# Last output tile of each half built in the shift buffer, with the two x/output slots swapped between halves so the next half's loads start earlier

A Trainium2 kernel in raw Bass, reviewed for correctness before it was run.

## The reference

~~~python
import numpy as np
import jax
import jax.numpy as jnp
def _softmax(x, axis=-1):
    return jax.nn.softmax(x, axis=axis)
def _gelu(x):
    return jax.nn.gelu(x, approximate=True)
def _silu(x):
    return jax.nn.silu(x)
def _sigmoid(x):
    return jax.nn.sigmoid(x)
def _layernorm(x, axis=-1, eps=1e-05):
    m = jnp.mean(x, axis=axis, keepdims=True)
    v = jnp.var(x, axis=axis, keepdims=True)
    return (x - m) / jnp.sqrt(v + eps)
def _scatter_add(tgt, idx, src, axis=0):
    return tgt.at[idx].add(src)
def _segment_sum(src, seg, n):
    return jax.ops.segment_sum(src, seg, n)
kernel_name = 'mk_rec_standalone_d1_rec_r8_756f7b'
def setup_inputs(seed: int=0):
    np.random.seed(seed)
    _w = jnp.asarray
    def _rec_inputs():
        import jax
        import jax.numpy as jnp
        _rk = jax.random.key(seed)
        r_x = -7.10856e-05 + 0.999911 * jax.random.normal(jax.random.fold_in(_rk, 1), (512, 512, 64), jnp.float32)
        return r_x
    r_x = _rec_inputs()
    def _L0_rec_setup():
        import jax, jax.numpy as jnp
        import numpy as np
        B, DIM, C = (256, 512, 64)
        INTER = DIM // 4
        EPS = 1e-05
        key = jax.random.key(seed)
        ks = jax.random.split(key, 14)
        def n(k, shape, scale=0.05):
            return jax.random.normal(k, shape, dtype=jnp.float32) * scale
        return {'x': jax.random.normal(ks[0], (B, DIM, C), dtype=jnp.float32), 'W1': n(ks[1], (C, INTER, DIM)), 'b1': n(ks[2], (C, INTER)), 'g1': 1.0 + n(ks[3], (C, INTER)), 'be1': n(ks[4], (C, INTER)), 'm1': n(ks[5], (C, INTER)), 'v1': jax.random.uniform(ks[6], (C, INTER), dtype=jnp.float32, minval=0.5, maxval=1.5), 'W2': n(ks[7], (C, DIM, INTER)), 'b2': n(ks[8], (C, DIM)), 'g2': 1.0 + n(ks[9], (C, DIM)), 'be2': n(ks[10], (C, DIM)), 'm2': n(ks[11], (C, DIM)), 'v2': jax.random.uniform(ks[12], (C, DIM), dtype=jnp.float32, minval=0.5, maxval=1.5)}
    _L0_rec_all = _L0_rec_setup()
    _L0_rec_in = {k: v for k, v in _L0_rec_all.items() if k in ('W1', 'b1', 'g1', 'be1', 'm1', 'v1', 'W2', 'b2', 'g2', 'be2', 'm2', 'v2')}
    del _L0_rec_all
    return {'r_x': r_x, 'L0_rec_W1': _L0_rec_in['W1'], 'L0_rec_b1': _L0_rec_in['b1'], 'L0_rec_g1': _L0_rec_in['g1'], 'L0_rec_be1': _L0_rec_in['be1'], 'L0_rec_m1': _L0_rec_in['m1'], 'L0_rec_v1': _L0_rec_in['v1'], 'L0_rec_W2': _L0_rec_in['W2'], 'L0_rec_b2': _L0_rec_in['b2'], 'L0_rec_g2': _L0_rec_in['g2'], 'L0_rec_be2': _L0_rec_in['be2'], 'L0_rec_m2': _L0_rec_in['m2'], 'L0_rec_v2': _L0_rec_in['v2']}
def reference(r_x, L0_rec_W1, L0_rec_b1, L0_rec_g1, L0_rec_be1, L0_rec_m1, L0_rec_v1, L0_rec_W2, L0_rec_b2, L0_rec_g2, L0_rec_be2, L0_rec_m2, L0_rec_v2):
    import jax
    import jax.numpy as jnp
    def _L0_rec_ref(x, W1, b1, g1, be1, m1, v1, W2, b2, g2, be2, m2, v2):
        import jax, jax.numpy as jnp
        import numpy as np
        B, DIM, C = (256, 512, 64)
        INTER = DIM // 4
        EPS = 1e-05
        h = jnp.einsum('bdc,cid->bci', x, W1) + b1[None]
        h = (h - m1[None]) * (g1[None] * jax.lax.rsqrt(v1 + EPS)[None]) + be1[None]
        h = jax.nn.relu(h)
        y = jnp.einsum('bci,cdi->bcd', h, W2) + b2[None]
        y = (y - m2[None]) * (g2[None] * jax.lax.rsqrt(v2 + EPS)[None]) + be2[None]
        w = jax.nn.sigmoid(jnp.transpose(y, (0, 2, 1)))
        return w
    y = _L0_rec_ref(r_x, L0_rec_W1, L0_rec_b1, L0_rec_g1, L0_rec_be1, L0_rec_m1, L0_rec_v1, L0_rec_W2, L0_rec_b2, L0_rec_g2, L0_rec_be2, L0_rec_m2, L0_rec_v2)
    return y
_drawn_inputs = setup_inputs
def setup_inputs(seed=0):
    import zlib
    import numpy as np
    out = dict(_drawn_inputs(seed))
    spreads = {}
    factors = {'L0_rec_b1': 5.659,
     'L0_rec_g1': 4.965,
     'L0_rec_be1': 5.899,
     'L0_rec_m1': 5.697,
     'L0_rec_g2': 200.0,
     'L0_rec_be2': 24.268,
     'L0_rec_v2': 21.836}
    for name, (base, spread) in spreads.items():
        noise = np.random.default_rng([zlib.crc32(name.encode()), seed]).standard_normal(out[name].shape)
        drawn = base * np.exp(spread * noise) if base else spread * noise
        out[name] = jnp.asarray(drawn.astype(out[name].dtype))
    for name, factor in factors.items():
        out[name] = (out[name] * factor).astype(out[name].dtype)
    return out
~~~

## The kernel before

This version passed the check below.

~~~python
import concourse.bass as bass
from concourse import mybir
from contextlib import ExitStack
def squeeze_expand_gate_kernel(nc, x, W1, b1, g1, be1, m1, v1, W2, b2, g2, be2, m2, v2, out):
    fp32, bf16 = mybir.dt.float32, mybir.dt.bfloat16
    ALU = mybir.AluOpType
    ACT = mybir.ActivationFunctionType
    P = nc.NUM_PARTITIONS
    EPS = 1e-5
    B, D, C = x.shape
    I = W1.shape[1]
    assert I == P and D % P == 0
    HALVES = 2
    TILES = B // (HALVES * P)
    CHUNKS = D // P
    BANK = 512
    GC = BANK // P
    GROUPS = C // GC
    LAST_T, LAST_J, LAST_G = TILES - 1, CHUNKS - 1, GROUPS - 1
    assert TILES == 2
    LOT = 2
    LOTS = GROUPS // LOT
    RAW = 4
    PIECES = 4
    LEAD = (LOT, RAW * LOT)
    PAIRS = C // 2
    PARTS = 3
    MM_BANKS = 4
    N_PHASE = CHUNKS * TILES * GROUPS
    N_ITEMS = CHUNKS * GROUPS
    with ExitStack() as ctx:
        def sb(name, shape, dt=fp32):
            return ctx.enter_context(nc.sbuf_tensor(name, shape, dt))
        def sem(name):
            return ctx.enter_context(nc.semaphore(name))
        h = sb("h", [P, C, TILES * P])
        wt = sb("wt", [P, C * P])
        wt_c = wt[:, :].rearrange("p (c n) -> p c n", c=C)
        spread = sb("spread", [P, C * P])
        shifts = spread[:, :].rearrange("p (g d c) -> p g d c", g=GROUPS, c=GC)
        slots = [sb(f"slot{t}", [P, P, C]) for t in range(TILES)]
        turned = [sb(f"turned{s}", [P, GC, P]) for s in range(2)]
        raw = [sb(f"raw{s}", [P, LOT * GC, P]) for s in range(RAW)]
        ident = sb("ident", [P, P])
        ones_at = sb("ones_at", [PARTS * PAIRS, PAIRS], bf16)
        s1t = sb("s1t", [P, C])
        t1t = sb("t1t", [P, C])
        s2t = sb("s2t", [P, CHUNKS, PAIRS, 2])
        t2p = sb("t2p", [PARTS * PAIRS, 2, D], bf16)
        R1, R2 = C, PARTS * PAIRS
        E2 = 2 * D
        tmp1 = h[:, C - 4:C, :].rearrange("p c b -> p (c b)")
        assert 7 * I <= 4 * TILES * P and 7 * E2 + E2 // 2 <= C * P
        prm1 = [tmp1[0:R1, k * I:(k + 1) * I] for k in range(7)]
        prm2 = [spread[0:R2, k * E2:(k + 1) * E2] for k in range(7)]
        part_bf = spread[0:R2, 7 * E2:7 * E2 + E2 // 2].bitcast(bf16)
        scale1, shift1, scale2 = prm1[1], prm1[0], prm2[1]
        psum = [ctx.enter_context(nc.psum_tensor(f"bank{k}", [P, BANK], fp32)) for k in range(8)]
        mm_bank = psum[0:MM_BANKS]
        turn_bank = psum[4:6]
        prep_bank1, spread_bank1 = [psum[6]], [psum[7]]
        prep_bank2, spread_bank2 = [psum[6], psum[4]], [psum[7], psum[5]]
        prep_bank0 = [psum[6], psum[7]]
        ident_made = sem("ident_made")
        params_loaded = [sem(f"params{k}_loaded") for k in (1, 2)]
        dve_step = sem("dve_step")
        root_asked = sem("root_asked")
        root_done = sem("root_done")
        bn1_worked = sem("bn1_worked")
        bn2_worked = sem("bn2_worked")
        bn_turned = sem("bn_turned")
        bn1_ready = sem("bn1_ready")
        bn2_ready = sem("bn2_ready")
        x_loaded = [sem(f"x_loaded{t}") for t in range(TILES)]
        raw_loaded = [sem(f"raw_loaded{s}") for s in range(RAW)]
        raw_scaled = sem("raw_scaled")
        turn_made = sem("turn_made")
        turn_copied = sem("turn_copied")
        prep_made = sem("prep_made")
        prep_copied = sem("prep_copied")
        spread_made = sem("spread_made")
        spread_copied = sem("spread_copied")
        group_made = sem("group_made")
        group_taken = sem("group_taken")
        relu_done = sem("relu_done")
        sigm_done = sem("sigm_done")
        stored = [[sem(f"stored{t}_{p}") for p in range(PIECES)] for t in range(TILES)]
        def products(half, phase, j, t, g):
            return (TILES * GROUPS) * j + (N_PHASE * (2 * half + phase) + t * GROUPS + g + 1)
        def turns(half, j, t, g):
            return (TILES * GROUPS) * j + (N_PHASE * half + t * GROUPS + g + 1)
        def items(half, phase, j, g):
            return GROUPS * j + (N_ITEMS * (2 * half + phase) + g + 1)
        def lots(half, phase, j, q):
            return LOTS * j + (N_ITEMS // LOT * (2 * half + phase) + q + 1)
        def spreads(half, j, g):
            return GROUPS * j + (N_ITEMS * half + g + 1)
        layer1, layer2 = (b1, g1, be1, m1, v1), (b2, g2, be2, m2, v2)
        block = ctx.enter_context(nc.Block())
        @block.sync
        def _(sp):
            def load_x(half, j, t, p):
                n = P // PIECES
                row = (half * TILES + t) * P
                sp.dma_start(slots[t][:, p * n:(p + 1) * n, :],
                             x[row:row + P, bass.ds(j * P + p * n, n), :]).then_inc(x_loaded[t], 16)
            def load_lot(half, phase, j, q):
                if type(j) is int and lots(half, phase, j, q) > RAW or type(j) is not int:
                    sp.wait_ge(prep_made, items(half, phase, j, LOT * (q - RAW) + LOT - 1))
                c = slice(q * LOT * GC, (q + 1) * LOT * GC)
                src = (W1[c, :, bass.ts(j, P)].rearrange("c i d -> i c d") if phase == 0 else
                       W2[c, bass.ts(j, P), :].rearrange("c d i -> d c i"))
                sp.dma_start(raw[q % RAW][:, :, :], src).then_inc(raw_loaded[q % RAW], 16)
            load_x(0, 0, 0, 0)
            for k in range(3, 5):
                sp.dma_start(prm1[k], layer1[k]).then_inc(params_loaded[0], 16)
            load_lot(0, 0, 0, 0)
            for p in range(1, PIECES):
                load_x(0, 0, 0, p)
            for q in range(1, LOTS - 2):
                load_lot(0, 0, 0, q)
            for p in range(PIECES):
                if p >= PIECES - 2:
                    load_lot(0, 0, 0, LOTS - PIECES + p)
                load_x(0, 0, LAST_T, p)
            for k in range(5):
                pairs = layer2[k].rearrange("(c two) d -> c (two d)", two=2)
                for part in range(PARTS):
                    sp.dma_start(prm2[k][part * PAIRS:(part + 1) * PAIRS], pairs).then_inc(params_loaded[1], 16)
            for half in range(HALVES):
                with sp.Fori(0, LAST_J) as j:
                    for q in range(RAW):
                        load_lot(half, 0, j + 1, q)
                    sp.wait_ge(turn_made, turns(half, j, 0, LAST_G))
                    for p in range(PIECES):
                        load_x(half, j + 1, 0, p)
                        load_lot(half, 0, j + 1, RAW + p)
                    sp.wait_ge(turn_made, turns(half, j, LAST_T, LAST_G))
                    for p in range(PIECES):
                        load_x(half, j + 1, LAST_T, p)
                with sp.Fori(0, CHUNKS) as k:
                    for q in range(LOTS):
                        load_lot(half, 1, k, q)
                if half < HALVES - 1:
                    for t in range(TILES):
                        for q in range(t * RAW, (t + 1) * RAW):
                            load_lot(half + 1, 0, 0, q)
                        for p in range(PIECES):
                            sp.wait_ge(stored[t][p], 16 * CHUNKS * (half + 1))
                            load_x(half + 1, 0, t, p)
        @block.gpsimd
        def _(pool):
            nc.gpsimd.memset(ident[:, :], 0.0).then_inc(ident_made, 1)
            pool.wait_ge(ident_made, 1)
            nc.gpsimd.affine_select(out=ident[:, :], in_=ident[:, :], compare_op=ALU.not_equal, fill=1.0,
                                    base=0, pattern=[[-1, P]], channel_multiplier=1).then_inc(ident_made, 1)
            def scale_lot(half, phase, j, q, scales):
                use = (LOTS // RAW) * (CHUNKS * (2 * half + phase)) + q // RAW + 1
                pool.wait_ge(raw_loaded[q % RAW], (16 * LOTS // RAW) * j + 16 * use)
                r = raw[q % RAW][:, :, :]
                nc.gpsimd.tensor_tensor(r, r, scales.unsqueeze(2).to_broadcast([P, LOT * GC, P]),
                                        ALU.mult).then_inc(raw_scaled, 1)
            pool.wait_ge(bn1_ready, 1)
            for half in range(HALVES):
                with pool.Fori(0, CHUNKS) as j:
                    for q in range(LOTS):
                        scale_lot(half, 0, j, q, s1t[:, q * LOT * GC:(q + 1) * LOT * GC])
                if half == 0:
                    pool.wait_ge(bn2_ready, 1)
                for k in range(CHUNKS):
                    for q in range(LOTS):
                        scale_lot(half, 1, k, q, s2t[:, k, :, :].rearrange("p c two -> p (c two)")
                                  [:, q * LOT * GC:(q + 1) * LOT * GC])
        @block.tensor
        def _(pe):
            def turn(half, j, t, g):
                if g == 0:
                    tiles = 16 * PIECES * (CHUNKS * half + 1)
                    pe.wait_ge(x_loaded[t], (16 * PIECES) * j + tiles)
                for c in range(GC):
                    tr = nc.tensor.transpose(turn_bank[g % 2][:, c * P:(c + 1) * P],
                                             slots[t][:, :, g * GC + c], ident[:, :])
                tr.then_inc(turn_made, 1)
            def prep(half, phase, j, g, banks):
                if g % LOT == 0:
                    pe.wait_ge(raw_scaled, lots(half, phase, j, g // LOT))
                if type(j) is not int or items(half, phase, j, g) > len(banks):
                    pe.wait_ge(prep_copied, items(half, phase, j, g - len(banks)))
                for c in range(GC):
                    tr = nc.tensor.transpose(banks[g % len(banks)][:, c * P:(c + 1) * P],
                                             raw[g // LOT % RAW][:, g % LOT * GC + c, :], ident[:, :])
                tr.then_inc(prep_made, 1)
            def spread_shifts(half, k, g, banks):
                if type(k) is not int or spreads(half, k, g) > len(banks):
                    pe.wait_ge(spread_copied, spreads(half, k, g - len(banks)))
                for n in range(GC // 2):
                    pair = g * GC // 2 + n
                    mm = nc.tensor.matmul(banks[g % len(banks)][:, n * 2 * P:(n + 1) * 2 * P],
                                          ones_at[:, pair:pair + 1].to_broadcast([R2, P]),
                                          t2p[:, :, bass.ts(k, P)], start=True, stop=True)
                mm.then_inc(spread_made, 1)
            def squeeze_tile(half, j, t, turn_next, between):
                for g in range(GROUPS):
                    if g < LAST_G:
                        turn(half, j, t, g + 1)
                    else:
                        turn_next()
                    pe.wait_ge(turn_copied, turns(half, j, t, g))
                    if t == 0:
                        pe.wait_ge(prep_copied, items(half, 0, j, g))
                    pe.wait_ge(group_taken, products(half, 0, j, t, g))
                    for c in range(GC):
                        mm = nc.tensor.matmul(mm_bank[g % MM_BANKS][:, c * P:(c + 1) * P],
                                              wt_c[:, g * GC + c, :], turned[g % 2][:, c, :],
                                              start=True, stop=True)
                    mm.then_inc(group_made, 1)
                    between(g)
            def expand_tile(half, k, t, between):
                pe.wait_ge(relu_done, GROUPS // 2 * (TILES * half + t + 1))
                for g in range(GROUPS):
                    if t == 0:
                        pe.wait_ge(prep_copied, items(half, 1, k, g))
                    pe.wait_ge(group_taken, products(half, 1, k, t, g))
                    for c in range(GC):
                        mm = nc.tensor.matmul(mm_bank[g % MM_BANKS][:, c * P:(c + 1) * P],
                                              h[:, g * GC + c, t * P:(t + 1) * P], wt_c[:, g * GC + c, :],
                                              start=True, stop=True)
                    mm.then_inc(group_made, 1)
                    between(g)
            def nothing(g=0):
                pass
            pe.wait_ge(ident_made, 2)
            pe.wait_ge(bn1_worked, 1)
            nc.tensor.transpose(mm_bank[0][:, 0:C], scale1, ident[0:R1, 0:R1])
            nc.tensor.transpose(mm_bank[0][:, C:2 * C], shift1, ident[0:R1, 0:R1]).then_inc(bn_turned, 1)
            for g in range(LEAD[0]):
                prep(0, 0, 0, g, prep_bank0)
            for half in range(HALVES):
                def squeeze_chunk(j, rest_of_first):
                    squeeze_tile(half, j, 0, lambda: turn(half, j, LAST_T, 0), rest_of_first)
                    squeeze_tile(half, j, LAST_T, lambda: turn(half, j + 1, 0, 0),
                                 lambda g: prep(half, 0, j + 1, g, prep_bank1))
                def rest_of_first(g):
                    if g + LEAD[half] < GROUPS:
                        prep(half, 0, 0, g + LEAD[half], prep_bank0)
                pe.wait_ge(prep_copied, items(half, 0, 0, LEAD[half] - 1))
                if half > 0:
                    pe.wait_ge(spread_copied, spreads(half - 1, LAST_J, LAST_G))
                turn(half, 0, 0, 0)
                squeeze_chunk(0, rest_of_first)
                with pe.Fori(1, LAST_J) as j:
                    squeeze_chunk(j, nothing)
                if half == 0:
                    pe.wait_ge(bn2_worked, 1)
                    pe.wait_ge(group_taken, products(0, 0, LAST_J, 0, MM_BANKS - 1))
                    for k in range(CHUNKS):
                        for two in range(2):
                            n = 2 * k + two
                            tr = nc.tensor.transpose(mm_bank[MM_BANKS - 1][:, n * PAIRS:(n + 1) * PAIRS],
                                                     scale2[0:PAIRS, two * D + k * P:two * D + (k + 1) * P],
                                                     ident[0:PAIRS, 0:PAIRS])
                    tr.then_inc(bn_turned, 1)
                    pe.wait_ge(bn2_ready, 1)
                squeeze_tile(half, LAST_J, 0, lambda: turn(half, LAST_J, LAST_T, 0), nothing)
                def first_of_phase2(g):
                    prep(half, 1, 0, g, prep_bank1)
                    spread_shifts(half, 0, g, spread_bank1)
                squeeze_tile(half, LAST_J, LAST_T, nothing, first_of_phase2)
                pe.wait_ge(prep_copied, items(half, 1, 0, LAST_G))
                pe.wait_ge(spread_copied, spreads(half, 0, LAST_G))
                with pe.Fori(0, LAST_J) as k:
                    expand_tile(half, k, 0, nothing)
                    def next_of_phase2(g):
                        prep(half, 1, k + 1, g, prep_bank2)
                        spread_shifts(half, k + 1, g, spread_bank2)
                    expand_tile(half, k, LAST_T, next_of_phase2)
                expand_tile(half, LAST_J, 0, nothing)
                def first_of_next_half(g):
                    if half < HALVES - 1 and g < LEAD[half + 1]:
                        prep(half + 1, 0, 0, g, prep_bank2)
                expand_tile(half, LAST_J, LAST_T, first_of_next_half)
        @block.scalar
        def _(act):
            for k in range(3):
                act.dma_start(prm1[k], layer1[k]).then_inc(params_loaded[0], 16)
            def root(layer, y):
                act.wait_ge(root_asked, layer)
                nc.scalar.activation(y, y, ACT.Sqrt).then_inc(root_done, 1)
            root(1, prm1[5])
            def copy_turned(half, j, t, g):
                act.wait_ge(turn_made, turns(half, j, t, g))
                nc.scalar.activation(turned[g % 2][:, :, :].rearrange("p c b -> p (c b)"),
                                     turn_bank[g % 2][:, :], ACT.Copy).then_inc(turn_copied, 1)
            def copy_prep(half, phase, j, g, banks):
                act.wait_ge(prep_made, items(half, phase, j, g))
                nc.scalar.activation(wt[:, g * BANK:(g + 1) * BANK], banks[g % len(banks)][:, :],
                                     ACT.Copy).then_inc(prep_copied, 1)
            def relu(half, t, g):
                act.wait_ge(group_taken, products(half, 0, LAST_J, t, g) + MM_BANKS)
                part = h[:, (g - 1) * GC:(g + 1) * GC, t * P:(t + 1) * P]
                nc.scalar.activation(part, part, ACT.Relu).then_inc(relu_done, 1)
            def sigmoid(half, k, t, g):
                act.wait_ge(group_taken, products(half, 1, k, t, g) + MM_BANKS)
                part = slots[t][:, :, (g - 1) * GC:(g + 1) * GC]
                nc.scalar.activation(part, part, ACT.Sigmoid).then_inc(sigm_done, 1)
            def turned_tile(half, j, t, turned_next, between):
                for g in range(GROUPS):
                    if g < LAST_G:
                        copy_turned(half, j, t, g + 1)
                    else:
                        turned_next()
                    between(g)
            def output_tile(half, k, t, between):
                for g in range(GROUPS):
                    between(g)
                    if g % 2 == 1 and g > 2:
                        sigmoid(half, k, t, g - 2)
                sigmoid(half, k, t, LAST_G)
                act.wait_ge(sigm_done, (GROUPS // 2 * TILES) * k + GROUPS // 2 * (TILES * CHUNKS * half + t + 1))
            def store(half, k, t, p):
                n = P // PIECES
                row = (half * TILES + t) * P
                act.dma_start(out[row:row + P, bass.ds(k * P + p * n, n), :],
                              slots[t][:, p * n:(p + 1) * n, :]).then_inc(stored[t][p], 16)
            def output_chunk(half, k, between, paced):
                output_tile(half, k, 0, nothing)
                for p in range(1 if paced else PIECES):
                    store(half, k, 0, p)
                def between_and_store(g):
                    between(g)
                    if paced and g % 3 == 2 and g // 3 + 1 < PIECES:
                        store(half, k, 0, g // 3 + 1)
                output_tile(half, k, LAST_T, between_and_store)
                for p in range(PIECES):
                    store(half, k, LAST_T, p)
            def nothing(g=0):
                pass
            for g in range(LEAD[0]):
                copy_prep(0, 0, 0, g, prep_bank0)
            for half in range(HALVES):
                def turned_chunk(j, rest_of_first, with_root2=False):
                    turned_tile(half, j, 0, lambda: copy_turned(half, j, LAST_T, 0), rest_of_first)
                    def next_of_phase1(g):
                        act.wait_ge(group_made, products(half, 0, j, LAST_T, g))
                        copy_prep(half, 0, j + 1, g, prep_bank1)
                        if with_root2 and g == 5:
                            root(2, prm2[5])
                    turned_tile(half, j, LAST_T, lambda: copy_turned(half, j + 1, 0, 0), next_of_phase1)
                def rest_of_first(g):
                    if g + LEAD[half] < GROUPS:
                        copy_prep(half, 0, 0, g + LEAD[half], prep_bank0)
                copy_turned(half, 0, 0, 0)
                turned_chunk(0, rest_of_first, with_root2=half == 0)
                with act.Fori(1, LAST_J) as j:
                    turned_chunk(j, nothing)
                def relus(t, g):
                    if g % 2 == 1 and g > 2:
                        relu(half, t, g - 2)
                    if g == LAST_G:
                        relu(half, t, g)
                def first_of_phase2(g):
                    act.wait_ge(group_made, products(half, 0, LAST_J, LAST_T, g))
                    copy_prep(half, 1, 0, g, prep_bank1)
                    relus(LAST_T, g)
                turned_tile(half, LAST_J, 0, lambda: copy_turned(half, LAST_J, LAST_T, 0), lambda g: relus(0, g))
                turned_tile(half, LAST_J, LAST_T, nothing, first_of_phase2)
                def next_of_phase2(g):
                    act.wait_ge(group_made, products(half, 1, k, LAST_T, g))
                    copy_prep(half, 1, k + 1, g, prep_bank2)
                def first_of_next_half(g):
                    if half < HALVES - 1 and g < LEAD[half + 1]:
                        act.wait_ge(group_made, products(half, 1, LAST_J, LAST_T, g))
                        copy_prep(half + 1, 0, 0, g, prep_bank2)
                with act.Fori(0, LAST_J) as k:
                    output_chunk(half, k, next_of_phase2, paced=True)
                output_chunk(half, LAST_J, first_of_next_half, paced=False)
            for t in range(TILES):
                for p in range(PIECES):
                    act.wait_ge(stored[t][p], 16 * CHUNKS * HALVES)
        @block.vector
        def _(dve):
            steps = [0]
            def step(instruction):
                steps[0] += 1
                instruction.then_inc(dve_step, 1)
                dve.wait_ge(dve_step, steps[0])
            def add_group(half, j, t, g, base):
                dve.wait_ge(group_made, products(half, 0, j, t, g))
                nc.vector.tensor_tensor(h[:, g * GC:(g + 1) * GC, t * P:(t + 1) * P],
                                        mm_bank[g % MM_BANKS][:, :].rearrange("p (c b) -> p c b", c=GC),
                                        base, ALU.add).then_inc(group_taken, 1)
            def so_far(t, g):
                return h[:, g * GC:(g + 1) * GC, t * P:(t + 1) * P]
            def shift1_of(g):
                return t1t[:, g * GC:(g + 1) * GC].unsqueeze(2).to_broadcast([P, GC, P])
            def copy_shifts(half, k, g, banks):
                dve.wait_ge(spread_made, spreads(half, k, g))
                nc.vector.tensor_copy(shifts[:, g, :, :],
                                      banks[g % len(banks)][:, :].rearrange("p (c d) -> p d c", c=GC)
                                      ).then_inc(spread_copied, 1)
            def output_tile(half, k, t, spread_next):
                if type(k) is int and k == 0:
                    dve.wait_ge(turn_made, turns(half, LAST_J, t, LAST_G))
                else:
                    for p in range(PIECES):
                        dve.wait_ge(stored[t][p], 16 * k + 16 * CHUNKS * half)
                for g in range(GROUPS):
                    if t == 0:
                        dve.wait_ge(spread_copied, spreads(half, k, g))
                    dve.wait_ge(group_made, products(half, 1, k, t, g))
                    nc.vector.tensor_tensor(slots[t][:, :, g * GC:(g + 1) * GC],
                                            mm_bank[g % MM_BANKS][:, :].rearrange("p (c d) -> p d c", c=GC),
                                            shifts[:, g, :, :], ALU.add).then_inc(group_taken, 1)
                    if spread_next and g > 0:
                        dve.wait_ge(group_taken, products(half, 1, k, t, g - 1) + MM_BANKS)
                        copy_shifts(half, k + 1, g - 1, spread_bank2)
                if spread_next:
                    dve.wait_ge(group_taken, products(half, 1, k, t, LAST_G) + MM_BANKS)
                    copy_shifts(half, k + 1, LAST_G, spread_bank2)
            b, g_, be, m, v, y, w = prm1
            dve.wait_ge(params_loaded[0], 16 * 5)
            step(nc.vector.tensor_scalar(v, v, EPS, None, ALU.add))
            nc.vector.reciprocal(y, v).then_inc(root_asked, 1)
            dve.wait_ge(root_done, 1)
            step(nc.vector.tensor_tensor(w, y, y, ALU.mult))
            step(nc.vector.tensor_tensor(w, w, v, ALU.mult))
            step(nc.vector.tensor_scalar(w, w, -0.5, 1.5, ALU.mult, ALU.add))
            step(nc.vector.tensor_tensor(y, y, w, ALU.mult))
            step(nc.vector.tensor_tensor(g_, g_, y, ALU.mult))
            step(nc.vector.tensor_tensor(b, b, m, ALU.subtract))
            step(nc.vector.tensor_tensor(b, b, g_, ALU.mult))
            nc.vector.tensor_tensor(b, b, be, ALU.add).then_inc(bn1_worked, 1)
            dve.wait_ge(bn_turned, 1)
            nc.vector.tensor_copy(s1t[:, :], mm_bank[0][:, 0:C]).then_inc(bn1_ready, 1)
            nc.vector.tensor_copy(t1t[:, :], mm_bank[0][:, C:2 * C]).then_inc(bn1_ready, 1)
            dve.wait_ge(bn1_ready, 2)
            dve.sem_inc(group_taken, MM_BANKS)
            def layer2_step(n):
                b, g_, be, m, v, y, w = prm2
                quarter = E2 // 4
                if n == 0:
                    dve.wait_ge(params_loaded[1], 16 * 5 * PARTS)
                    step(nc.vector.tensor_scalar(v, v, EPS, None, ALU.add))
                if n < 4:
                    inv = nc.vector.reciprocal(y[:, n * quarter:(n + 1) * quarter], v[:, n * quarter:(n + 1) * quarter])
                    if n == 3:
                        inv.then_inc(root_asked, 1)
                elif n == 4:
                    dve.wait_ge(root_done, 2)
                    step(nc.vector.tensor_tensor(w, y, y, ALU.mult))
                elif n == 5:
                    step(nc.vector.tensor_tensor(w, w, v, ALU.mult))
                elif n == 6:
                    step(nc.vector.tensor_scalar(w, w, -0.5, 1.5, ALU.mult, ALU.add))
                elif n == 7:
                    step(nc.vector.tensor_tensor(y, y, w, ALU.mult))
                elif n == 8:
                    step(nc.vector.tensor_tensor(g_, g_, y, ALU.mult))
                elif n == 9:
                    step(nc.vector.tensor_tensor(b, b, m, ALU.subtract))
                elif n == 10:
                    step(nc.vector.tensor_tensor(b, b, g_, ALU.mult))
                elif n == 11:
                    step(nc.vector.tensor_tensor(b, b, be, ALU.add))
                elif n - 12 < PARTS:
                    rows = slice((n - 12) * PAIRS, (n - 11) * PAIRS)
                    step(nc.vector.tensor_copy(part_bf, b))
                    step(nc.vector.tensor_copy(t2p[rows].rearrange("p two d -> p (two d)"), part_bf[rows]))
                    step(nc.vector.tensor_tensor(b, b, part_bf, ALU.subtract))
                else:
                    dve.wait_ge(ident_made, 2)
                    for part in range(PARTS):
                        rows = slice(part * PAIRS, (part + 1) * PAIRS)
                        last = nc.vector.tensor_copy(ones_at[rows], ident[rows, rows])
                    last.then_inc(bn2_worked, 1)
            assert GROUPS >= 13 + PARTS
            for half in range(HALVES):
                for t in range(TILES):
                    for g in range(GROUPS):
                        add_group(half, 0, t, g, shift1_of(g))
                        if half == 0 and t == LAST_T:
                            layer2_step(g)
                with dve.Fori(1, LAST_J) as j:
                    for t in range(TILES):
                        for g in range(GROUPS):
                            add_group(half, j, t, g, so_far(t, g))
                if half == 0:
                    dve.wait_ge(bn_turned, 2)
                    nc.vector.tensor_copy(s2t[:, :, :, :].rearrange("p k c two -> p k two c"),
                                          mm_bank[MM_BANKS - 1][:, 0:CHUNKS * C].rearrange(
                                              "p (k two c) -> p k two c", k=CHUNKS, two=2)
                                          ).then_inc(bn2_ready, 1)
                else:
                    dve.wait_ge(group_taken, products(half - 1, 1, LAST_J, LAST_T, LAST_G) + MM_BANKS)
                for t in range(TILES):
                    for g in range(GROUPS):
                        add_group(half, LAST_J, t, g, so_far(t, g))
                        if t == LAST_T:
                            copy_shifts(half, 0, g, spread_bank1)
                for t in range(TILES):
                    output_tile(half, 0, t, t == LAST_T)
                with dve.Fori(1, LAST_J) as k:
                    for t in range(TILES):
                        output_tile(half, k, t, t == LAST_T)
                for t in range(TILES):
                    output_tile(half, LAST_J, t, False)
_INS = ["r_x", "L0_rec_W1", "L0_rec_b1", "L0_rec_g1", "L0_rec_be1", "L0_rec_m1", "L0_rec_v1",
        "L0_rec_W2", "L0_rec_b2", "L0_rec_g2", "L0_rec_be2", "L0_rec_m2", "L0_rec_v2"]
def kernel(**inputs):
    import numpy as _np
    import concourse.bacc as _bacc
    from concourse import mybir as _mybir
    from concourse.bass_utils import run_bass_kernel_spmd as _run
    nc = _bacc.Bacc("TRN2", target_bir_lowering=False, num_devices=1, dynamic_dma_scratch_size=1024)
    arrays, args = {}, []
    for name in _INS:
        a = _np.ascontiguousarray(inputs[name])
        arrays[name] = a
        args.append(nc.dram_tensor(name, a.shape, _mybir.dt.from_np(a.dtype), kind="ExternalInput").ap())
    shape = inputs["r_x"].shape
    args.append(nc.dram_tensor("out", shape, _mybir.dt.float32, kind="ExternalOutput").ap())
    squeeze_expand_gate_kernel(nc, *args)
    return _run(nc, [arrays], core_ids=[0]).results[0]["out"]
~~~

## The change

The last output tile of a half needs its shifts for the last time, so the kernel adds into the shift buffer in place, applies the sigmoid there and stores from there. One x slot therefore comes free a whole tile earlier. The second half takes its first x tile into that slot, which means the slots swap roles through `x_tile`. To make this possible `shifts` takes the `[p, d, c]` layout of an output tile, and four `last_stored` semaphores follow the stores that leave from it.

~~~diff
--- before.py
+++ after.py
@@ -35,11 +35,11 @@
             return ctx.enter_context(nc.semaphore(name))
         h = sb("h", [P, C, TILES * P])
         wt = sb("wt", [P, C * P])
         wt_c = wt[:, :].rearrange("p (c n) -> p c n", c=C)
-        spread = sb("spread", [P, C * P])
-        shifts = spread[:, :].rearrange("p (g d c) -> p g d c", g=GROUPS, c=GC)
-        slots = [sb(f"slot{t}", [P, P, C]) for t in range(TILES)]
+        spread = sb("spread", [P, P * C])
+        shifts = spread[:, :].rearrange("p (d c) -> p d c", c=C)
+        slots = [sb(f"slot{s}", [P, P, C]) for s in range(TILES)]
         turned = [sb(f"turned{s}", [P, GC, P]) for s in range(2)]
         raw = [sb(f"raw{s}", [P, LOT * GC, P]) for s in range(RAW)]
         ident = sb("ident", [P, P])
         ones_at = sb("ones_at", [PARTS * PAIRS, PAIRS], bf16)
@@ -84,8 +84,15 @@
         group_taken = sem("group_taken")
         relu_done = sem("relu_done")
         sigm_done = sem("sigm_done")
         stored = [[sem(f"stored{t}_{p}") for p in range(PIECES)] for t in range(TILES)]
+        last_stored = [sem(f"last_stored{p}") for p in range(PIECES)]
+        def x_tile(half, t):
+            return slots[(t + half) % TILES]
+        def out_tile(half, k, t):
+            return shifts if type(k) is int and k == LAST_J and t == LAST_T else x_tile(half, t)
+        def stores(half, k, t):
+            return 16 * k + 16 * ((CHUNKS if t < LAST_T else LAST_J) * half + 1)
         def products(half, phase, j, t, g):
             return (TILES * GROUPS) * j + (N_PHASE * (2 * half + phase) + t * GROUPS + g + 1)
         def turns(half, j, t, g):
             return (TILES * GROUPS) * j + (N_PHASE * half + t * GROUPS + g + 1)
@@ -101,9 +108,9 @@
         def _(sp):
             def load_x(half, j, t, p):
                 n = P // PIECES
                 row = (half * TILES + t) * P
-                sp.dma_start(slots[t][:, p * n:(p + 1) * n, :],
+                sp.dma_start(x_tile(half, t)[:, p * n:(p + 1) * n, :],
                              x[row:row + P, bass.ds(j * P + p * n, n), :]).then_inc(x_loaded[t], 16)
             def load_lot(half, phase, j, q):
                 if type(j) is int and lots(half, phase, j, q) > RAW or type(j) is not int:
                     sp.wait_ge(prep_made, items(half, phase, j, LOT * (q - RAW) + LOT - 1))
@@ -145,9 +152,9 @@
                     for t in range(TILES):
                         for q in range(t * RAW, (t + 1) * RAW):
                             load_lot(half + 1, 0, 0, q)
                         for p in range(PIECES):
-                            sp.wait_ge(stored[t][p], 16 * CHUNKS * (half + 1))
+                            sp.wait_ge(stored[LAST_T - t][p], stores(half, LAST_J - 1 if t == 0 else LAST_J, LAST_T - t))
                             load_x(half + 1, 0, t, p)
         @block.gpsimd
         def _(pool):
             nc.gpsimd.memset(ident[:, :], 0.0).then_inc(ident_made, 1)
@@ -178,9 +185,9 @@
                     tiles = 16 * PIECES * (CHUNKS * half + 1)
                     pe.wait_ge(x_loaded[t], (16 * PIECES) * j + tiles)
                 for c in range(GC):
                     tr = nc.tensor.transpose(turn_bank[g % 2][:, c * P:(c + 1) * P],
-                                             slots[t][:, :, g * GC + c], ident[:, :])
+                                             x_tile(half, t)[:, :, g * GC + c], ident[:, :])
                 tr.then_inc(turn_made, 1)
             def prep(half, phase, j, g, banks):
                 if g % LOT == 0:
                     pe.wait_ge(raw_scaled, lots(half, phase, j, g // LOT))
@@ -300,9 +307,9 @@
                 part = h[:, (g - 1) * GC:(g + 1) * GC, t * P:(t + 1) * P]
                 nc.scalar.activation(part, part, ACT.Relu).then_inc(relu_done, 1)
             def sigmoid(half, k, t, g):
                 act.wait_ge(group_taken, products(half, 1, k, t, g) + MM_BANKS)
-                part = slots[t][:, :, (g - 1) * GC:(g + 1) * GC]
+                part = out_tile(half, k, t)[:, :, (g - 1) * GC:(g + 1) * GC]
                 nc.scalar.activation(part, part, ACT.Sigmoid).then_inc(sigm_done, 1)
             def turned_tile(half, j, t, turned_next, between):
                 for g in range(GROUPS):
                     if g < LAST_G:
@@ -319,10 +326,11 @@
                 act.wait_ge(sigm_done, (GROUPS // 2 * TILES) * k + GROUPS // 2 * (TILES * CHUNKS * half + t + 1))
             def store(half, k, t, p):
                 n = P // PIECES
                 row = (half * TILES + t) * P
-                act.dma_start(out[row:row + P, bass.ds(k * P + p * n, n), :],
-                              slots[t][:, p * n:(p + 1) * n, :]).then_inc(stored[t][p], 16)
+                tile = out_tile(half, k, t)
+                act.dma_start(out[row:row + P, bass.ds(k * P + p * n, n), :], tile[:, p * n:(p + 1) * n, :]
+                              ).then_inc(last_stored[p] if tile is shifts else stored[t][p], 16)
             def output_chunk(half, k, between, paced):
                 output_tile(half, k, 0, nothing)
                 for p in range(1 if paced else PIECES):
                     store(half, k, 0, p)
@@ -375,9 +383,11 @@
                     output_chunk(half, k, next_of_phase2, paced=True)
                 output_chunk(half, LAST_J, first_of_next_half, paced=False)
             for t in range(TILES):
                 for p in range(PIECES):
-                    act.wait_ge(stored[t][p], 16 * CHUNKS * HALVES)
+                    act.wait_ge(stored[t][p], stores(HALVES - 1, LAST_J - t, t))
+            for p in range(PIECES):
+                act.wait_ge(last_stored[p], 16 * HALVES)
         @block.vector
         def _(dve):
             steps = [0]
             def step(instruction):
@@ -394,24 +404,26 @@
             def shift1_of(g):
                 return t1t[:, g * GC:(g + 1) * GC].unsqueeze(2).to_broadcast([P, GC, P])
             def copy_shifts(half, k, g, banks):
                 dve.wait_ge(spread_made, spreads(half, k, g))
-                nc.vector.tensor_copy(shifts[:, g, :, :],
+                nc.vector.tensor_copy(shifts[:, :, g * GC:(g + 1) * GC],
                                       banks[g % len(banks)][:, :].rearrange("p (c d) -> p d c", c=GC)
                                       ).then_inc(spread_copied, 1)
             def output_tile(half, k, t, spread_next):
                 if type(k) is int and k == 0:
                     dve.wait_ge(turn_made, turns(half, LAST_J, t, LAST_G))
+                elif type(k) is int and k == LAST_J and t == LAST_T:
+                    dve.wait_ge(group_taken, products(half, 1, k, 0, LAST_G) + MM_BANKS)
                 else:
                     for p in range(PIECES):
-                        dve.wait_ge(stored[t][p], 16 * k + 16 * CHUNKS * half)
+                        dve.wait_ge(stored[t][p], stores(half, k, t) - 16)
                 for g in range(GROUPS):
                     if t == 0:
                         dve.wait_ge(spread_copied, spreads(half, k, g))
                     dve.wait_ge(group_made, products(half, 1, k, t, g))
-                    nc.vector.tensor_tensor(slots[t][:, :, g * GC:(g + 1) * GC],
+                    nc.vector.tensor_tensor(out_tile(half, k, t)[:, :, g * GC:(g + 1) * GC],
                                             mm_bank[g % MM_BANKS][:, :].rearrange("p (c d) -> p d c", c=GC),
-                                            shifts[:, g, :, :], ALU.add).then_inc(group_taken, 1)
+                                            shifts[:, :, g * GC:(g + 1) * GC], ALU.add).then_inc(group_taken, 1)
                     if spread_next and g > 0:
                         dve.wait_ge(group_taken, products(half, 1, k, t, g - 1) + MM_BANKS)
                         copy_shifts(half, k + 1, g - 1, spread_bank2)
                 if spread_next:
@@ -490,9 +502,10 @@
                                           mm_bank[MM_BANKS - 1][:, 0:CHUNKS * C].rearrange(
                                               "p (k two c) -> p k two c", k=CHUNKS, two=2)
                                           ).then_inc(bn2_ready, 1)
                 else:
-                    dve.wait_ge(group_taken, products(half - 1, 1, LAST_J, LAST_T, LAST_G) + MM_BANKS)
+                    for p in range(PIECES):
+                        dve.wait_ge(last_stored[p], 16 * half)
                 for t in range(TILES):
                     for g in range(GROUPS):
                         add_group(half, LAST_J, t, g, so_far(t, g))
                         if t == LAST_T:
~~~

## The check

The check is the build for the chip, then a run in the instruction-level simulator with its race detector on. The run must end, and the outputs must be finite and agree with the reference within bounds. The ways it can end:

A. it passes
B. a data race: two accesses to the same memory (SBUF, PSUM or DRAM) that nothing orders, a PSUM bank conflict among them
C. a semaphore race: a wait that different increments can meet, or an increment or clear that is not ordered with a wait and can change what the wait sees
D. deadlock or hang: instructions wait on each other for ever, whether the build finds the cycle, the simulator stops, or the run times out
E. NaN or inf turns up in an output or on the way
F. wrong values: finite, but they differ from the reference by more than the check allows
G. a read of memory that was never written or still holds another tile's data, or an access out of bounds
H. the build refuses the kernel: no space, an operand or instruction that the hardware rules do not allow, or a check of the builder such as low-precision accumulation
I. the chip stops the program with an error

## The review, before the run

Constants: TILES 2, CHUNKS 4, GROUPS 16, GC 4, PIECES 4, HALVES 2.

**Shift buffer as output (highest risk).** In the tile k=3, t=1, DVE writes `shifts[:, :, 4g:4g+4]` while reading the same slice.
- The copies that filled the slice were waited for at t=0, by `dve.wait_ge(spread_copied, spreads(half, k, g))` for every g.
- The t=0 reads are finished by `dve.wait_ge(group_taken, products(half, 1, k, 0, LAST_G) + MM_BANKS)`. The offset is right because `sem_inc(group_taken, MM_BANKS)` seeds 4.
- Input and output patterns are identical, as in `add_group` with `so_far`, so there is no shifted overlap.
- ACT's sigmoid waits on `group_taken` for the second group of its pair. The stores follow the `sigm_done` wait.

**Refill of the shift buffer in half 1.** The first `copy_shifts(1, 0, g, ...)` comes after `dve.wait_ge(last_stored[p], 16 * half)` for all four pieces. Each store follows every sigmoid of the tile, which follows every DVE add. The removed `group_taken` wait is thus implied. There is no cycle: from half 1, ACT needs only `prep_made` of its first eight groups before these stores, and nothing that lies behind this wait.

**New layout against the parameters held in `spread`.** Copy g=0 now touches the whole row, where it used to touch only 512 columns. Every parameter access must therefore end before the first copy.
- The loads are covered by `params_loaded[1]` at 240 and ACT's root by `root_done` at 2.
- PE's read of `scale2` is covered by `bn_turned` at 2. The remaining DVE arithmetic on the parameters goes through `step`, and the reciprocals precede `root_done`.
- All of these waits stand before the first copy.

**Interleaved slices.** `copy_shifts(k + 1, g - 1)` runs beside the add of group g. The slices are strided and disjoint. `slots` already had this pattern, with ACT's sigmoid beside DVE's later groups, and the earlier version passed.

**Slot swap.** Half 0 uses slots 0 and 1 for t=0 and t=1; half 1 uses 1 and 0.
- The load for (1, t=0) writes `slots[1]` after `stored[1][p]` reaches `stores(0, 2, 1)` = 48. That is k=2, the last use of the slot, since k=3, t=1 goes to `shifts`.
- The load for (1, t=1) writes `slots[0]` after `stored[0][p]` reaches 64, which is four stores.
- `load_x`, `turn`, `sigmoid`, the DVE add and `store` all go through `x_tile` or `out_tile`. No direct `slots[t]` remains.

**Counts.**
- `stored[0]` goes 64 then 128. DVE in half 1 waits for 80, 96 and 112 before k=1, 2 and 3.
- `stored[1]` goes 48 then 96. DVE in half 1 waits for 64 and 80 before k=1 and 2.
- ACT's final waits are `stores(1, 3, 0)` = 128, `stores(1, 2, 1)` = 96 and `last_stored` = 32. All match.
- Only one store per semaphore is in flight, since the next write to that tile waits for it or for an x load behind it.
- `x_loaded` keeps 64 per chunk. Half 1's first wait is 320.

**Earlier start of half 1.** PE can now turn x while ACT finishes half 0.
- The turn banks, psum 4 and 5, also served as `prep_bank2[1]` and `spread_bank2[1]`. PE waits for `prep_copied` of group 7 and `spread_copied` of the last spread before `turn(half, 0, 0, 0)`.
- The squeeze products still need `turn_copied`, which ACT gives only after its half-0 sigmoids. `group_taken` still guards the product banks.

**Deadlock.** SP loads lots 0–3, whose waits are 122 to 128 on `prep_made`, before it waits for 48. Lots 4–7 come before the wait for 64. Neither depends on half-1 x.

**Build.** The SBUF size is unchanged and there are four more semaphores. `tile is shifts` compares the object that `out_tile` returns. A loop register fails `type(k) is int`, so loop trips use the slots. `stores(half, k, t) - 16` subtracts from a register expression, a form not used before.

**Numerics.** The same additions and sigmoid are done, in another buffer.

Least trust: the second fill of `shifts` in half 1, which rests entirely on the `last_stored` waits. The waits are complete.

Chances: A 90%, B 4%, C 1%, D 1%, E 0.5%, F 1%, G 0.5%, H 2%, I 0%.

Forecast: A.

## The result

The version passed the check.

## An earlier try

An earlier version of this change failed with a semaphore race:

~~~text
SemaphoreRace: Activation (I-6170) increments semaphore 132:stored1_0 from 48 to 64 and is not ordered after SP (I-300)'s wait for it >= 48, which can be met by Activation (I-6090) (incremented it to 48) and also by this update: on hardware the wait may pass after either.
~~~

From that version to this one:

~~~diff
--- before.py
+++ after.py
@@ -85,10 +85,13 @@
         relu_done = sem("relu_done")
         sigm_done = sem("sigm_done")
         stored = [[sem(f"stored{t}_{p}") for p in range(PIECES)] for t in range(TILES)]
+        last_stored = [sem(f"last_stored{p}") for p in range(PIECES)]
         def x_tile(half, t):
             return slots[(t + half) % TILES]
         def out_tile(half, k, t):
             return shifts if type(k) is int and k == LAST_J and t == LAST_T else x_tile(half, t)
+        def stores(half, k, t):
+            return 16 * k + 16 * ((CHUNKS if t < LAST_T else LAST_J) * half + 1)
         def products(half, phase, j, t, g):
             return (TILES * GROUPS) * j + (N_PHASE * (2 * half + phase) + t * GROUPS + g + 1)
         def turns(half, j, t, g):
@@ -149,9 +152,8 @@
                     for t in range(TILES):
                         for q in range(t * RAW, (t + 1) * RAW):
                             load_lot(half + 1, 0, 0, q)
-                        before = CHUNKS * half + (LAST_J if t == 0 else CHUNKS)
                         for p in range(PIECES):
-                            sp.wait_ge(stored[LAST_T - t][p], 16 * before)
+                            sp.wait_ge(stored[LAST_T - t][p], stores(half, LAST_J - 1 if t == 0 else LAST_J, LAST_T - t))
                             load_x(half + 1, 0, t, p)
         @block.gpsimd
         def _(pool):
@@ -325,8 +327,9 @@
             def store(half, k, t, p):
                 n = P // PIECES
                 row = (half * TILES + t) * P
-                act.dma_start(out[row:row + P, bass.ds(k * P + p * n, n), :],
-                              out_tile(half, k, t)[:, p * n:(p + 1) * n, :]).then_inc(stored[t][p], 16)
+                tile = out_tile(half, k, t)
+                act.dma_start(out[row:row + P, bass.ds(k * P + p * n, n), :], tile[:, p * n:(p + 1) * n, :]
+                              ).then_inc(last_stored[p] if tile is shifts else stored[t][p], 16)
             def output_chunk(half, k, between, paced):
                 output_tile(half, k, 0, nothing)
                 for p in range(1 if paced else PIECES):
@@ -381,7 +384,9 @@
                 output_chunk(half, LAST_J, first_of_next_half, paced=False)
             for t in range(TILES):
                 for p in range(PIECES):
-                    act.wait_ge(stored[t][p], 16 * CHUNKS * HALVES)
+                    act.wait_ge(stored[t][p], stores(HALVES - 1, LAST_J - t, t))
+            for p in range(PIECES):
+                act.wait_ge(last_stored[p], 16 * HALVES)
         @block.vector
         def _(dve):
             steps = [0]
@@ -410,7 +415,7 @@
                     dve.wait_ge(group_taken, products(half, 1, k, 0, LAST_G) + MM_BANKS)
                 else:
                     for p in range(PIECES):
-                        dve.wait_ge(stored[t][p], 16 * k + 16 * CHUNKS * half)
+                        dve.wait_ge(stored[t][p], stores(half, k, t) - 16)
                 for g in range(GROUPS):
                     if t == 0:
                         dve.wait_ge(spread_copied, spreads(half, k, g))
@@ -499,7 +504,7 @@
                                           ).then_inc(bn2_ready, 1)
                 else:
                     for p in range(PIECES):
-                        dve.wait_ge(stored[LAST_T][p], 16 * CHUNKS * half)
+                        dve.wait_ge(last_stored[p], 16 * half)
                 for t in range(TILES):
                     for g in range(GROUPS):
                         add_group(half, LAST_J, t, g, so_far(t, g))
~~~

## Which parts matter

Each of these was run through the same check:

- the change without its part at lines 105 to 149 (from `sp.dma_start(slots[t][:, p * n:(p + 1) * n, :],`) of the kernel before: deadlocked ("DeadlockException: Deadlock detected! / simulate(): machine quiescent with 31 timeline(s) still parked — deadlock: /   core 0 I-316: parked on SemWait { wait: SyncWait { sync_type: semaphore, id: 132, ant_name: Some("stored1_0"), wait_mode: sem_ge_imm, wait_value: Some(64), wait_reg: None }, receive_overhead_ns: 0 }")
- the change without its part at lines 323 to 379 (from `act.dma_start(out[row:row + P, bass.ds(k * P + p * n, n), :],`) of the kernel before: failed with a data race ("RaceCondition: Single-core race (core 0) / READ(slot1) without proper synchronization with prior op WRITE(slot1) that updates x_loaded0 to 272, but this READ only waited on x_loaded0 >= 256. Both are SDMA packets (numbered per (queue, engine) ring, over the whole run, in the order their producers registered them): prior is packets on HWDGE queue of SP (qSPDynamicHW) engines 0,1,2,3,4,5,6,7,8,9,10,11,12,13,14,15 (#117 on engine 0); current is packets on HWDGE queue of Activation (qActDynamicHW) engines 0,1,2,3,4,5,6,7,8,9,10,11,12,13,14,15 (#31 on engine ")
- the change without its part at lines 411 to 494 (from `nc.vector.tensor_tensor(slots[t][:, :, g * GC:(g + 1) * GC],`) of the kernel before: was refused by the build ("IndexError: too many indices for AP: access pattern is 3-dimensional, but 4 were indexed /   line 534, in kernel: squeeze_expand_gate_kernel(nc, *args) /   line 390, in squeeze_expand_gate_kernel: @block.vector")

## Why

The riskiest place is SP's early reload of `slots[1]`. In half 0 the x/output slot of t=1 is used for the last time by the store of k=2, because `out_tile` sends k=3, t=1 to `shifts`. SP therefore waits for `stores(0, 2, 1)` = 32 + 16 = 48 on each `stored[1][p]` and then loads half 1's first x tile there.

That wait is sound only if nothing but the third store can bring the count to 48. The earlier try let the k=3 store from `shifts` also increment `stored[1][p]`. In that version DVE no longer waits for `stored[1]` before the last tile; its `elif` waits on `group_taken` instead. So the fourth store was ordered neither behind the third's completion nor behind SP's wait, and the detector named an update from 48 to 64 that could also meet that wait. The cure is `last_stored[p] if tile is shifts else stored[t][p]`. The next increment of `stored[1][p]` after 48 is now half 1's k=0 store. It depends on x that SP loads only after the wait.

Moving the fourth store away changes every later count of `stored[1]`; those of `stored[0]` stay as they were. `stored[1]` gains three increments a half and `stored[0]` four, which `stores` encodes as `(CHUNKS if t < LAST_T else LAST_J) * half + 1`.
- SP's second wait is `stores(0, 3, 0)` = 64 on `stored[0]`.
- DVE in half 1 waits on `stored[0]` for 80, 96 and 112, and on `stored[1]` for 64 and 80.
- ACT ends with 128, 96, and 32 on `last_stored`.

Leaving out SP's part shows what an old count does. In code order SP then waits for `stored1_0` at 64 ahead of its load of half 1's second x tile. Half 0 supplies only three increments, 48. The fourth comes from ACT's store at k=0, t=1 of half 1. That store lies behind PE's wait for `x_loaded[1]` at 320, which needs the load behind SP's wait. The run deadlocked with SP's wait parked at 64.

The stores must leave from the buffer the sigmoid was written to. With the store part left out, all stores read `slots[t]`, while SP still reloads `slots[1]` after 48. The race report names a write that brings `x_loaded0` to 272. Four chunks of 64 give 256, so this is the first piece of half 1. The only half-0 store from slot 1 that the wait at 48 does not cover is the fourth, k=3.

The in-place add is ordered as follows. The shift copies are awaited at t=0 through `spread_copied`. The t=0 readers are finished by `dve.wait_ge(group_taken, products(half, 1, k, 0, LAST_G) + MM_BANKS)`. Output and second input name the same slice, so no element is overwritten before it is read. `spread_next` is false for this chunk, so no copy refills the buffer. The sigmoid waits on `group_taken` and the stores on `sigm_done`.

Half 1's first refill of `shifts` comes after `dve.wait_ge(last_stored[p], 16 * half)` for all four pieces. The next increment, to 32, comes from half 1's own last tile, which lies after that wait.

The layout change must reach every user of `shifts`. The third partial run kept a four-index access on a three-dimensional pattern, and the build refused it.

Several things are not settled. That third run stopped at the build, so it says nothing about the `last_stored` wait that it also removed. Dropping only that wait, or only the `group_taken` wait before the last tile, was not run. Whether the earlier start saves time is not shown.

## On a chip

The semaphore race of the earlier try is also a hazard on the chip, where DMA completions arrive piecemeal: the Trainium skill's page "DMA: Bandwidth & Descriptors" says that two DMAs in flight on one semaphore can fill a wait's count before the earlier one has landed. By the code's counts each `stored` and `last_stored` semaphore has one store in flight at a time, but no chip run is shown.

## The review in hindsight

The forecast of A was right. The deciding step was the slot-swap count: "The load for (1, t=0) writes `slots[1]` after `stored[1][p]` reaches `stores(0, 2, 1)` = 48", backed by the totals 48 and 96 for `stored[1]` and by "Only one store per semaphore is in flight". Both the earlier try and the deadlocked partial run turn on exactly this semaphore.

There is one gap. The review named "the second fill of `shifts` in half 1" as the place of least trust; no run shown tests that wait alone, while the earlier try failed at SP's wait for 48. It explained why slot 1 is free at 48, but never said why the k=3 store must count on a separate semaphore. The `elif` in DVE's `output_tile` shows it: the last tile skips the `stored[1]` wait, so a shared count would let the fourth store meet SP's wait.

The doubt over `stores(half, k, t) - 16` on a loop register is closed by the pass.

## What to carry to other kernels

When the last use of a buffer moves elsewhere, ask whether the moved DMA still increments the old buffer's semaphore and whether its old ordering behind the previous DMA is gone. If so, a wait for the earlier count can be met by the wrong store, and the moved one needs its own semaphore or an ordering behind the previous DMA's completion or behind that wait. Then recompute every wait on the old semaphore across all later trips, since an old total can become a deadlock, and check that producer, in-place operation and store all name the same buffer.
